# A change to a kernel

A Trainium2 kernel in raw Bass. Each change is traced through the code before it is run; then its result is given, and at the end why.

## The inputs

From the reference program:

~~~python
kernel_name = 'mk_dlrm_tower_d1_rec_r8_5889e6'
~~~

The reference program's inputs, by name, type and shape:

~~~text
dense_ctx: float32 [512, 16]
ids: int32 [512, 32]
tbl_0: float32 [1250, 64]
tbl_1: float32 [1250, 64]
tbl_2: float32 [12500, 64]
tbl_3: float32 [1250, 64]
tbl_4: float32 [12500, 64]
tbl_5: float32 [1250, 64]
tbl_6: float32 [12500, 64]
tbl_7: float32 [1250, 64]
tbl_8: float32 [1000, 64]
tbl_9: float32 [12500, 64]
tbl_10: float32 [125000, 64]
tbl_11: float32 [1250, 64]
tbl_12: float32 [1250, 64]
tbl_13: float32 [12500, 64]
tbl_14: float32 [12500, 64]
tbl_15: float32 [125000, 64]
tbl_16: float32 [1250, 64]
tbl_17: float32 [1000, 64]
tbl_18: float32 [1250, 64]
tbl_19: float32 [125000, 64]
tbl_20: float32 [1250, 64]
tbl_21: float32 [1000, 64]
tbl_22: float32 [1250, 64]
tbl_23: float32 [12500, 64]
tbl_24: float32 [1250, 64]
tbl_25: float32 [1250, 64]
tbl_26: float32 [1250, 64]
tbl_27: float32 [1250, 64]
tbl_28: float32 [1250, 64]
tbl_29: float32 [1250, 64]
tbl_30: float32 [1250, 64]
tbl_31: float32 [1250, 64]
W_top1: float32 [272, 512]
b_top1: float32 [512]
W_top2: float32 [512, 256]
b_top2: float32 [256]
W_top3: float32 [256, 1]
L0_rec_kernel: float32 [64, 496, 64]
L0_rec_W: float32 [256, 496]
L0_rec_b: float32 [256]
~~~

## The kernel

This version passes the check below.

~~~python
from contextlib import ExitStack
import concourse.bass as bass
from concourse import mybir
F32 = mybir.dt.float32
F32R = mybir.dt.float32r
U32 = mybir.dt.uint32
ALU = mybir.AluOpType
ACT = mybir.ActivationFunctionType
P = 128
BATCH = 512
FIELDS = 32
EMB = 64
D1 = 256
CTX = 16
H1, H2 = 512, 256
BT = BATCH // P
CHUNKS = FIELDS // 2
TILES = [(c, i) for c in range(CHUNKS) for i in range(2 * c + 1)]
NT = len(TILES)
GROUPS = NT // 2
COLS = 4
SLOTS = 16
WIN = COLS * SLOTS
WINS = NT // WIN
KS = 8
SLICES = NT // KS
K_RAW = 2
K_RING = 10
POOL_FROM = 16
POOL_LEAD = 40
T_RING = 3
LEAD = 4
E_RING = 3
G_RING = 4
LATE = SLICES - 8
CTX_ROWS = 96
PROD_RING = 4
def pair_index(i, j):
    return i * FIELDS - i * (i + 1) // 2 + (j - i - 1)
def last_group(c):
    return ((c + 1) ** 2 - 1) // 2
def plan():
    steps, slices, chunks = [], 0, 0
    for g in range(GROUPS):
        room = (2 * g - KS) // KS + K_RING
        while chunks < CHUNKS and chunks * chunks - min(LEAD, max(0, 2 * chunks - 2)) <= 2 * g + 1:
            while slices < min(POOL_FROM, room, 2 + 3 * chunks):
                steps.append(("split", slices))
                slices += 1
            steps.append(("fields", chunks))
            chunks += 1
        while slices < SLICES and KS * slices <= 2 * g + 1 + KS:
            steps.append(("split", slices))
            slices += 1
        steps.append(("group", g))
        if g % 4 == 3 and slices < min(SLICES, room, max(POOL_FROM, (2 * g + POOL_LEAD) // KS)):
            steps.append(("split", slices))
            slices += 1
    return steps
def build(nc, ids, tables, kern, w_pairs, b_int, ctx_rows, w_ctx_rows, w1, b1, w2, b2, w3, ident, selector, out):
    steps = plan()
    with ExitStack() as ctx:
        def sb(name, shape, dt=F32):
            return ctx.enter_context(nc.sbuf_tensor(name, shape, dt))
        def sem(name):
            return ctx.enter_context(nc.semaphore(name))
        ids_sb = sb("ids_sb", [P, BT, FIELDS], U32)
        gathered = sb("gathered", [P, G_RING, BT, 2 * EMB])
        x_split = sb("x_split", [P, FIELDS, BATCH], F32R)
        partner = sb("partner", [P, E_RING, BATCH])
        k_raw = sb("k_raw", [P, K_RAW, KS * P])
        k_hi = sb("k_hi", [P, K_RING, KS, P], F32R)
        k_lo = sb("k_lo", [P, K_RING, KS, P], F32R)
        prod = sb("prod", [P, PROD_RING, 2, BATCH])
        pair_sums = sb("pair_sums", [P, WINS, BATCH])
        ident_sb = sb("ident_sb", [P, P])
        sel_sb = sb("sel_sb", [P, 2 * 32 - 2])
        w_pairs_sb = sb("w_pairs_sb", [P, WINS, D1])
        ctx_split = sb("ctx_split", [CTX_ROWS, BATCH], F32R)
        w_ctx_split = sb("w_ctx_split", [CTX_ROWS, H1], F32R)
        w1_sb = gathered[:, 0:2].rearrange("p r t n -> p (r t n)").rearrange("p (k n) -> p k n", n=H1)
        w2_sb = gathered[:, 2:4].rearrange("p r t n -> p (r t n)").rearrange("p (k n) -> p k n", n=H2)
        w3_sb = sb("w3_sb", [P, H2 // P])
        b_int_sb = sb("b_int_sb", [P, D1 // P])
        b1_sb = sb("b1_sb", [P, H1 // P])
        b2_sb = sb("b2_sb", [P, H2 // P])
        y_sb = sb("y_sb", [1, BATCH])
        h1_sb = prod[:, 0:2].rearrange("p a b n -> p (a b) n")
        h2_sb = prod[:, 2]
        ctx_raw, w_ctx_raw = prod[0:CTX_ROWS, 3, 0], prod[0:CTX_ROWS, 3, 1]
        def late(s, n):
            return [k[:, s % K_RING].rearrange("p k m -> p (k m)").rearrange("p (a n) -> p a n", n=n)
                    for k in (k_hi, k_lo)]
        w1_hi, w1_lo = late(LATE, H1)
        wp_hi, wp_lo = late(LATE + 1, D1)
        sums_hi, sums_lo = zip(*(late(LATE + 2 + k, BATCH) for k in range(2)))
        z_hi, z_lo = late(LATE + 4, BATCH)
        t_ps = ctx.enter_context(nc.psum_tensor("t_ps", [P, T_RING, 2, BATCH], F32))
        tp_ps = ctx.enter_context(nc.psum_tensor("tp_ps", [P, BATCH], F32))
        sum_ps = ctx.enter_context(nc.psum_tensor("sum_ps", [P, BATCH], F32))
        ids_in = sem("ids_in")
        ident_in = sem("ident_in")
        top_in = sem("top_in")
        ctx_in = sem("ctx_in")
        ctx_rounded = sem("ctx_rounded")
        ctx_ready = sem("ctx_ready")
        late_rounded = sem("late_rounded")
        late_ready = sem("late_ready")
        last_rounded = sem("last_rounded")
        last_ready = sem("last_ready")
        z_rounded = sem("z_rounded")
        late_in = sem("late_in")
        raw_in = [sem(f"raw_in{r}") for r in range(K_RAW)]
        rows_in = [sem(f"rows_in{r}") for r in range(G_RING)]
        k_rounded = sem("k_rounded")
        k_ready_v = sem("k_ready_v")
        k_ready_p = sem("k_ready_p")
        def wait_split(engine, s):
            if s < POOL_FROM:
                engine.wait_ge(k_ready_v, s + 1)
            else:
                engine.wait_ge(k_ready_p, s - POOL_FROM + 1)
        turned = sem("turned")
        high_ready = sem("high_ready")
        low_ready = sem("low_ready")
        partner_ready = sem("partner_ready")
        t_ready = sem("t_ready")
        prod_ready = sem("prod_ready")
        prod_used = sem("prod_used")
        window_kept = sem("window_kept")
        z_done = sem("z_done")
        z_kept = sem("z_kept")
        h1_done = sem("h1_done")
        h1_kept_a = sem("h1_kept_a")
        h1_kept_v = sem("h1_kept_v")
        h2_done = sem("h2_done")
        h2_kept_a = sem("h2_kept_a")
        h2_kept_v = sem("h2_kept_v")
        y_done = sem("y_done")
        y_kept = sem("y_kept")
        stored = sem("stored")
        block = ctx.enter_context(nc.Block())
        TOP = [(w_pairs_sb[:], w_pairs),
               (w3_sb[:], w3), (b_int_sb[:], b_int), (b1_sb[:], b1), (b2_sb[:], b2)]
        n_top = 16 * len(TOP)
        def late_splits():
            yield w1_hi, w1_lo, w1_sb
            yield wp_hi, wp_lo, w_pairs_sb[:]
            yield sums_hi[0], sums_lo[0], pair_sums[:, 0:2]
            yield sums_hi[1][:, 0:1], sums_lo[1][:, 0:1], pair_sums[:, 2:3]
        @block.sync
        def _(sp):
            sp.dma_start(ids_sb[:], ids.bitcast(U32).rearrange("(t p) f -> p t f", p=P)).then_inc(ids_in, 16)
            sp.dma_start(ident_sb[:], ident).then_inc(ident_in, 16)
            sp.dma_start(sel_sb[:], selector).then_inc(ident_in, 16)
            sp.dma_start(ctx_raw, ctx_rows).then_inc(ctx_in, 16)
            sp.dma_start(w_ctx_raw, w_ctx_rows).then_inc(ctx_in, 16)
            for s in range(SLICES):
                if s >= K_RAW:
                    wait_split(sp, s - K_RAW)
                for half in range(2):
                    sp.dma_start(k_raw[half * EMB:(half + 1) * EMB, s % K_RAW, :],
                                 kern[:, s * KS * P:(s + 1) * KS * P]).then_inc(raw_in[s % K_RAW], 16)
                if s == K_RAW:
                    for dst, src in TOP:
                        sp.dma_start(dst, src).then_inc(top_in, 16)
            sp.wait_ge(turned, CHUNKS)
            sp.dma_start(w1_sb, w1[0:D1].rearrange("(k p) n -> p k n", p=P)).then_inc(late_in, 16)
            sp.dma_start(w2_sb, w2.rearrange("(k p) n -> p k n", p=P)).then_inc(late_in, 16)
            sp.wait_ge(y_kept, 1)
            sp.dma_start(out.rearrange("b a -> a b"), y_sb[:]).then_inc(stored, 16)
            sp.wait_ge(stored, 16)
        @block.gpsimd
        def _(pool):
            pool.wait_ge(ids_in, 16)
            def gather(c):
                if c >= G_RING:
                    pool.wait_ge(turned, c - G_RING + 1)
                for f in range(2):
                    for t in range(BT):
                        pool.indirect_dma_start(
                            gathered[:, c % G_RING, t, f * EMB:(f + 1) * EMB], None, tables[2 * c + f],
                            bass.IndirectOffsetOnAxis(ap=ids_sb[:, t, 2 * c + f:2 * c + f + 1], axis=0),
                        ).then_inc(rows_in[c % G_RING], 16)
            for c in range(G_RING - 1):
                gather(c)
            for kind, n in steps:
                if kind == "fields" and n + G_RING - 1 < CHUNKS:
                    gather(n + G_RING - 1)
                if kind == "split" and n >= POOL_FROM:
                    pool.wait_ge(k_rounded, n + 1)
                    hi = k_hi[:, n % K_RING].rearrange("p k m -> p (k m)")
                    lo = k_lo[:, n % K_RING].rearrange("p k m -> p (k m)")
                    pool.tensor_tensor(lo, k_raw[:, n % K_RAW, :], hi.bitcast(F32), ALU.subtract).then_inc(k_ready_p, 1)
            for n, (hi, lo, whole) in enumerate(late_splits()):
                pool.wait_ge(late_rounded, n + 1)
                pool.tensor_tensor(lo, whole, hi.bitcast(F32), ALU.subtract).then_inc(late_ready, 1)
        @block.tensor
        def _(pe):
            def turn(c):
                if c == 0:
                    pe.wait_ge(ident_in, 32)
                pe.wait_ge(rows_in[c % G_RING], 2 * BT * 16 * (c // G_RING + 1))
                if c >= 1:
                    pe.wait_ge(high_ready, 2 * c)
                for t in range(BT):
                    mm = pe.transpose(tp_ps[:, t * P:(t + 1) * P], gathered[:, c % G_RING, t], ident_sb[:])
                mm.then_inc(turned, 1)
            def products(g):
                if g >= T_RING:
                    pe.wait_ge(prod_ready, g - T_RING + 1)
                for h in range(2):
                    t = 2 * g + h
                    c, i = TILES[t]
                    s, k = t // KS, t % KS
                    if t % KS == 0:
                        wait_split(pe, s)
                    if i == 0 or (i == 1 and h == 0):
                        pe.wait_ge(low_ready, 2 * c + 2)
                    pe.matmul(t_ps[:, g % T_RING, h, :], k_hi[:, s % K_RING, k, :], x_split[:, i, :], start=True, stop=False)
                    mm = pe.matmul(t_ps[:, g % T_RING, h, :], k_lo[:, s % K_RING, k, :], x_split[:, i, :],
                                   start=False, stop=True)
                mm.then_inc(t_ready, 1)
            def reduce(q):
                w, k = q // SLOTS, q % SLOTS
                pe.wait_ge(prod_ready, 2 * q + 2)
                if k == 0 and w >= 1:
                    pe.wait_ge(window_kept, w)
                for j in range(COLS):
                    t = COLS * q + j
                    mm = pe.matmul(sum_ps[32 * j:32 * j + 32, :], sel_sb[:, 30 - 2 * k:62 - 2 * k],
                                   prod[:, (t // 2) % PROD_RING, t % 2, :], start=(k == 0), stop=(k == SLOTS - 1),
                                   tile_position=(0, 32 * j))
                mm.then_inc(prod_used, 1)
            for kind, n in steps:
                if kind == "fields":
                    turn(n)
                if kind == "group":
                    products(n)
                    if n % 2 == 1 and n >= 3:
                        reduce((n - 3) // 2)
            def three(out, w_hi, w_lo, x_hi, x_lo, start, stop):
                pe.matmul(out, w_hi, x_hi, start=start, stop=False)
                pe.matmul(out, w_hi, x_lo, start=False, stop=False)
                return pe.matmul(out, w_lo, x_hi, start=False, stop=stop)
            z_ps = t_ps[:, (GROUPS - 3) % T_RING]
            def z_windows(windows):
                for m in range(D1 // P):
                    for w in windows:
                        cols = slice(m * P, (m + 1) * P)
                        mm = three(z_ps[:, m, :], wp_hi[:, w, cols], wp_lo[:, w, cols], sums_hi[w // 2][:, w % 2, :],
                                   sums_lo[w // 2][:, w % 2, :], start=(w == 0), stop=(w == WINS - 1))
                    if w == WINS - 1:
                        mm.then_inc(z_done, 1)
            pe.wait_ge(late_ready, 4)
            pe.wait_ge(prod_ready, GROUPS - 2)
            z_windows(range(WINS - 1))
            reduce(GROUPS // 2 - 1)
            h1_ps = [t_ps[:, g % T_RING, h, :] for g in (GROUPS - 2, GROUPS - 1) for h in range(2)]
            pe.wait_ge(ctx_ready, 2)
            for n in range(H1 // P):
                pe.matmul(h1_ps[n], w_ctx_split[:, n * P:(n + 1) * P], ctx_split[:], start=True, stop=False)
            pe.wait_ge(last_ready, 1)
            z_windows([WINS - 1])
            for n, m in [(0, 0), (1, 0), (0, 1), (1, 1), (2, 0), (2, 1), (3, 0), (3, 1)]:
                if n == 0:
                    pe.wait_ge(z_kept, m + 1)
                cols = slice(n * P, (n + 1) * P)
                mm = three(h1_ps[n], w1_hi[:, m, cols], w1_lo[:, m, cols], z_hi[:, m, :], z_lo[:, m, :],
                           start=False, stop=(m == 1))
                if m == 1:
                    mm.then_inc(h1_done, 1)
            h2_ps = [tp_ps[:], sum_ps[:]]
            for m in range(H1 // P):
                pe.wait_ge(h1_kept_a if m % 2 == 0 else h1_kept_v, m // 2 + 1)
                for n in range(H2 // P):
                    mm = pe.matmul(h2_ps[n], w2_sb[:, m, n * P:(n + 1) * P], h1_sb[:, m, :],
                                   start=(m == 0), stop=(m == H1 // P - 1))
                    if m == H1 // P - 1:
                        mm.then_inc(h2_done, 1)
            for m in range(H2 // P):
                pe.wait_ge(h2_kept_a if m == 0 else h2_kept_v, 1)
                mm = pe.matmul(z_ps[0:1, 0, :], w3_sb[:, m:m + 1], h2_sb[:, m, :], start=(m == 0),
                               stop=(m == H2 // P - 1))
            mm.then_inc(y_done, 1)
        @block.scalar
        def _(act):
            def keep_window(w):
                act.wait_ge(prod_used, SLOTS * (w + 1))
                act.copy(pair_sums[:, w, :], sum_ps[:]).then_inc(window_kept, 1)
            act.wait_ge(ctx_in, 32)
            act.copy(ctx_split[:], ctx_raw).then_inc(ctx_rounded, 1)
            act.copy(w_ctx_split[:], w_ctx_raw).then_inc(ctx_rounded, 1)
            for kind, n in steps:
                if kind == "split":
                    act.wait_ge(raw_in[n % K_RAW], 32 * (n // K_RAW + 1))
                    if n >= K_RING:
                        act.wait_ge(t_ready, (n - K_RING + 1) * KS // 2)
                    act.copy(k_hi[:, n % K_RING].rearrange("p k m -> p (k m)"), k_raw[:, n % K_RAW, :]).then_inc(k_rounded, 1)
                if kind == "fields":
                    act.wait_ge(turned, n + 1)
                    if n >= E_RING:
                        act.wait_ge(prod_ready, last_group(n - E_RING) + 1)
                    act.copy(partner[:, n % E_RING, :], tp_ps[:]).then_inc(partner_ready, 1)
                    for f in range(2):
                        rows = slice(f * EMB, (f + 1) * EMB)
                        act.copy(x_split[rows, 2 * n + f, :], tp_ps[rows, :]).then_inc(high_ready, 1)
                if kind == "group" and n % 2 == 1 and n >= 3 and (n - 3) // 2 % SLOTS == SLOTS - 1 and n < GROUPS - 1:
                    keep_window((n - 3) // 2 // SLOTS)
                if kind == "group" and n == LATE * KS // 2 + 20:
                    act.wait_ge(late_in, 32)
                    act.wait_ge(top_in, n_top)
                    act.wait_ge(t_ready, (LATE + 5) * KS // 2)
                    for hi, _, whole in late_splits():
                        act.copy(hi, whole).then_inc(late_rounded, 1)
            act.wait_ge(prod_used, SLOTS * WINS)
            act.copy(sums_hi[1][:, 1, :], sum_ps[:]).then_inc(last_rounded, 1)
            for m in range(2):
                act.wait_ge(z_done, m + 1)
                act.activation(z_hi[:, m, :], t_ps[:, (GROUPS - 3) % T_RING, m, :], ACT.Identity,
                               bias=b_int_sb[:, m:m + 1]).then_inc(z_rounded, 1)
            for m in (0, 2):
                act.wait_ge(h1_done, m + 1)
                act.activation(h1_sb[:, m, :], t_ps[:, (GROUPS - 2 + m // 2) % T_RING, m % 2, :], ACT.Relu,
                               bias=b1_sb[:, m:m + 1]).then_inc(h1_kept_a, 1)
            act.wait_ge(h2_done, 1)
            act.activation(h2_sb[:, 0, :], tp_ps[:], ACT.Relu, bias=b2_sb[:, 0:1]).then_inc(h2_kept_a, 1)
            act.wait_ge(y_done, 1)
            act.copy(y_sb[:], t_ps[0:1, (GROUPS - 3) % T_RING, 0, :]).then_inc(y_kept, 1)
        @block.vector
        def _(dve):
            for n, (parts, raw, row) in enumerate([(ctx_split, ctx_raw, 32), (w_ctx_split, w_ctx_raw, 64)]):
                dve.wait_ge(ctx_rounded, n + 1)
                low = parts[row:row + CTX, :]
                dve.tensor_tensor(low, raw[row:row + CTX, :], low.bitcast(F32), ALU.subtract).then_inc(ctx_ready, 1)
            for kind, n in steps:
                if kind == "split" and n < POOL_FROM:
                    dve.wait_ge(k_rounded, n + 1)
                    hi = k_hi[:, n % K_RING].rearrange("p k m -> p (k m)")
                    lo = k_lo[:, n % K_RING].rearrange("p k m -> p (k m)")
                    dve.tensor_tensor(lo, k_raw[:, n % K_RAW, :], hi.bitcast(F32), ALU.subtract).then_inc(k_ready_v, 1)
                if kind == "fields":
                    for f in range(2):
                        dve.wait_ge(high_ready, 2 * n + f + 1)
                        rows, other = slice(f * EMB, (f + 1) * EMB), slice((1 - f) * EMB, (2 - f) * EMB)
                        dve.tensor_tensor(x_split[other, 2 * n + f, :], partner[rows, n % E_RING, :],
                                          x_split[rows, 2 * n + f, :].bitcast(F32), ALU.subtract).then_inc(low_ready, 1)
                if kind == "group":
                    c0, c1 = TILES[2 * n][0], TILES[2 * n + 1][0]
                    dve.wait_ge(t_ready, n + 1)
                    if n >= PROD_RING:
                        dve.wait_ge(prod_used, (n - PROD_RING) // 2 + 1)
                    dve.wait_ge(partner_ready, c1 + 1)
                    a, b = c0 % E_RING, c1 % E_RING
                    q = partner[:, a:a + 1, :].broadcast_to([P, 2, BATCH])
                    if b == a + 1:
                        q = partner[:, a:b + 1, :]
                    if b < a:
                        q = partner[:, ::-(E_RING - 1), :]
                    dve.tensor_tensor(prod[:, n % PROD_RING], t_ps[:, n % T_RING], q, ALU.mult).then_inc(prod_ready, 1)
            dve.wait_ge(last_rounded, 1)
            dve.tensor_tensor(sums_lo[1][:, 1, :], sum_ps[:], sums_hi[1][:, 1, :].bitcast(F32),
                              ALU.subtract).then_inc(last_ready, 1)
            dve.wait_ge(top_in, n_top)
            for m in range(2):
                dve.wait_ge(z_rounded, m + 1)
                dve.scalar_tensor_tensor(out=z_lo[:, m, :], in0=t_ps[:, (GROUPS - 3) % T_RING, m, :],
                                         scalar=b_int_sb[:, m:m + 1], in1=z_hi[:, m, :].bitcast(F32), op0=ALU.add,
                                         op1=ALU.subtract).then_inc(z_kept, 1)
            for m in (1, 3):
                dve.wait_ge(h1_done, m + 1)
                dve.tensor_scalar(h1_sb[:, m, :], t_ps[:, (GROUPS - 2 + m // 2) % T_RING, m % 2, :], b1_sb[:, m:m + 1],
                                  0.0, ALU.add, ALU.max).then_inc(h1_kept_v, 1)
            dve.wait_ge(h2_done, 2)
            dve.tensor_scalar(h2_sb[:, 1, :], sum_ps[:], b2_sb[:, 1:2], 0.0, ALU.add, ALU.max).then_inc(h2_kept_v, 1)
def kernel(**inputs):
    import numpy as np
    import concourse.bacc as bacc
    from concourse.bass_utils import run_bass_kernel_spmd
    kern = np.asarray(inputs["L0_rec_kernel"])
    w = np.asarray(inputs["L0_rec_W"])
    kern_tiles = np.zeros((EMB, NT, 2, EMB), kern.dtype)
    w_pairs = np.zeros((P, WINS, D1), w.dtype)
    for t, (c, i) in enumerate(TILES):
        for h in range(2):
            j = 2 * c + h
            if i < j:
                kern_tiles[:, t, h, :] = kern[:, pair_index(i, j), :].T
                q, k = t // COLS, t // COLS % SLOTS
                w_pairs[32 * (t % COLS) + 2 * k + h, q // SLOTS, :] = w[:, pair_index(i, j)]
    def three_times(rows):
        out = np.zeros((CTX_ROWS, rows.shape[1]), rows.dtype)
        for k in range(3):
            out[32 * k:32 * k + CTX] = rows
        return out
    selector = np.zeros((P, 62), np.float32)
    selector[0:EMB, 30] = 1
    selector[EMB:P, 31] = 1
    arrays = {
        "ids": np.asarray(inputs["ids"]),
        **{f"tbl_{f}": np.asarray(inputs[f"tbl_{f}"]) for f in range(FIELDS)},
        "kern": kern_tiles.reshape(EMB, NT * P),
        "w_pairs": w_pairs,
        "b_int": np.asarray(inputs["L0_rec_b"]).reshape(-1, P).T,
        "ctx_rows": three_times(np.asarray(inputs["dense_ctx"]).T),
        "w_ctx_rows": three_times(np.asarray(inputs["W_top1"])[D1:]),
        "w1": np.asarray(inputs["W_top1"]),
        "b1": np.asarray(inputs["b_top1"]).reshape(-1, P).T,
        "w2": np.asarray(inputs["W_top2"]),
        "b2": np.asarray(inputs["b_top2"]).reshape(-1, P).T,
        "w3": np.asarray(inputs["W_top3"]).reshape(-1, P).T,
        "ident": np.eye(P, dtype=np.float32),
        "selector": selector,
    }
    nc = bacc.Bacc("TRN2", target_bir_lowering=False, num_devices=1)
    arrays = {f"in_{name}": np.ascontiguousarray(a) for name, a in arrays.items()}
    aps = {name[3:]: nc.dram_tensor(name, a.shape, mybir.dt.from_np(a.dtype), kind="ExternalInput").ap()
           for name, a in arrays.items()}
    tables = [aps.pop(f"tbl_{f}") for f in range(FIELDS)]
    out = nc.dram_tensor("out_y", (BATCH, 1), F32, kind="ExternalOutput").ap()
    build(nc, tables=tables, out=out, **aps)
    return run_bass_kernel_spmd(nc, [arrays], core_ids=[0]).results[0]["out_y"]
~~~

## The check

Each version is built for the chip and then run in the instruction-level simulator with its race detector on. The run must end, and the outputs must be finite and agree with the reference within bounds. A version can fail by a data race, a semaphore race, a deadlock, NaN or inf, wrong values, a read of memory that it has not written, or a refusal by the build. The simulator fills memory that was never written with NaN and refuses most reads of bytes that still belong to an earlier tile.

## Change 1, to the kernel above

~~~diff
--- before.py
+++ after.py
@@ -4,6 +4,7 @@
 F32 = mybir.dt.float32
 F32R = mybir.dt.float32r
 U32 = mybir.dt.uint32
+I32 = mybir.dt.int32
 ALU = mybir.AluOpType
 ACT = mybir.ActivationFunctionType
 P = 128
@@ -15,6 +16,12 @@
 H1, H2 = 512, 256
 BT = BATCH // P
 CHUNKS = FIELDS // 2
+CHUNK_ORDER = [0, 1, 8, 2, 10, 3, 4, 5, 6, 7, 9, 11, 12, 13, 14, 15]
+FIELD = [2 * k + f for k in CHUNK_ORDER for f in range(2)]
+ONE_HOT = (0, 2, 4)
+FIELDS_FIRST = [0, 2, 1]
+V_ROWS = 125
+OH_RING = 4
 TILES = [(c, i) for c in range(CHUNKS) for i in range(2 * c + 1)]
 NT = len(TILES)
 GROUPS = NT // 2
@@ -25,7 +32,7 @@
 KS = 8
 SLICES = NT // KS
 K_RAW = 2
-K_RING = 10
+K_RING = 8
 POOL_FROM = 16
 POOL_LEAD = 40
 T_RING = 3
@@ -37,17 +44,21 @@
 PROD_RING = 4
 def pair_index(i, j):
     return i * FIELDS - i * (i + 1) // 2 + (j - i - 1)
+GATHERED = [c for c in range(CHUNKS) if c not in ONE_HOT]
+FIELDS_ORDER = FIELDS_FIRST + [c for c in range(CHUNKS) if c not in FIELDS_FIRST]
 def last_group(c):
     return ((c + 1) ** 2 - 1) // 2
 def plan():
     steps, slices, chunks = [], 0, 0
     for g in range(GROUPS):
         room = (2 * g - KS) // KS + K_RING
-        while chunks < CHUNKS and chunks * chunks - min(LEAD, max(0, 2 * chunks - 2)) <= 2 * g + 1:
+        while chunks < CHUNKS and (chunks < len(FIELDS_FIRST) or
+                                   chunks * chunks - min(LEAD, max(0, 2 * chunks - 2)) <= 2 * g + 1):
             while slices < min(POOL_FROM, room, 2 + 3 * chunks):
                 steps.append(("split", slices))
                 slices += 1
-            steps.append(("fields", chunks))
+            c = FIELDS_ORDER[chunks]
+            steps.append(("one_hot" if c in ONE_HOT else "fields", c))
             chunks += 1
         while slices < SLICES and KS * slices <= 2 * g + 1 + KS:
             steps.append(("split", slices))
@@ -57,7 +68,7 @@
             steps.append(("split", slices))
             slices += 1
     return steps
-def build(nc, ids, tables, kern, w_pairs, b_int, ctx_rows, w_ctx_rows, w1, b1, w2, b2, w3, ident, selector, out):
+def build(nc, ids, ids_t, iota, pick, tables, kern, w_pairs, b_int, ctx_rows, w_ctx_rows, w1, b1, w2, b2, w3, ident, selector, out):
     steps = plan()
     with ExitStack() as ctx:
         def sb(name, shape, dt=F32):
@@ -66,6 +77,11 @@
             return ctx.enter_context(nc.semaphore(name))
         ids_sb = sb("ids_sb", [P, BT, FIELDS], U32)
         gathered = sb("gathered", [P, G_RING, BT, 2 * EMB])
+        table_raw = sb("table_raw", [V_ROWS, 2, 10 * EMB])
+        table_split = sb("table_split", [V_ROWS, 2, 10, 2 * EMB], F32R)
+        one_hot = sb("one_hot", [V_ROWS, OH_RING, BATCH], F32R)
+        iota_sb = sb("iota_sb", list(iota.shape))
+        pick_sb = sb("pick_sb", [P, 3 * EMB], F32R)
         x_split = sb("x_split", [P, FIELDS, BATCH], F32R)
         partner = sb("partner", [P, E_RING, BATCH])
         k_raw = sb("k_raw", [P, K_RAW, KS * P])
@@ -73,6 +89,7 @@
         k_lo = sb("k_lo", [P, K_RING, KS, P], F32R)
         prod = sb("prod", [P, PROD_RING, 2, BATCH])
         pair_sums = sb("pair_sums", [P, WINS, BATCH])
+        ids_raw, ids_f = pair_sums[0:V_ROWS, 0:2].bitcast(I32), pair_sums[0:V_ROWS, 2:4]
         ident_sb = sb("ident_sb", [P, P])
         sel_sb = sb("sel_sb", [P, 2 * 32 - 2])
         w_pairs_sb = sb("w_pairs_sb", [P, WINS, D1])
@@ -84,9 +101,9 @@
         b_int_sb = sb("b_int_sb", [P, D1 // P])
         b1_sb = sb("b1_sb", [P, H1 // P])
         b2_sb = sb("b2_sb", [P, H2 // P])
-        y_sb = sb("y_sb", [1, BATCH])
         h1_sb = prod[:, 0:2].rearrange("p a b n -> p (a b) n")
-        h2_sb = prod[:, 2]
+        h2_sb, y_sb = prod[:, 2], prod[0:1, 3, 0]
+        pick_raw = prod[:, 2, 0, 0:3 * EMB]
         ctx_raw, w_ctx_raw = prod[0:CTX_ROWS, 3, 0], prod[0:CTX_ROWS, 3, 1]
         def late(s, n):
             return [k[:, s % K_RING].rearrange("p k m -> p (k m)").rearrange("p (a n) -> p a n", n=n)
@@ -102,6 +119,8 @@
         ident_in = sem("ident_in")
         top_in = sem("top_in")
         ctx_in = sem("ctx_in")
+        pick_in = sem("pick_in")
+        pick_ready = sem("pick_ready")
         ctx_rounded = sem("ctx_rounded")
         ctx_ready = sem("ctx_ready")
         late_rounded = sem("late_rounded")
@@ -121,6 +140,36 @@
             else:
                 engine.wait_ge(k_ready_p, s - POOL_FROM + 1)
         turned = sem("turned")
+        table_in = [sem(f"table_in{k}") for k in range(2)]
+        table_rounded = sem("table_rounded")
+        table_ready = sem("table_ready")
+        one_hot_ready = sem("one_hot_ready")
+        one_hot_used = sem("one_hot_used")
+        rows_picked = sem("rows_picked")
+        x_kept = sem("x_kept")
+        small, before = [], 0
+        for c in [c for c in FIELDS_ORDER if c in ONE_HOT]:
+            for f in range(2):
+                per = tables[FIELD[2 * c + f]].shape[0] // V_ROWS
+                small.append((FIELD[2 * c + f], per, 0 if per == 10 else 10, before))
+                before += per
+        def small_of(c, f):
+            return 2 * [c for c in FIELDS_ORDER if c in ONE_HOT].index(c) + f
+        def wait_bank(engine, c):
+            k = FIELDS_ORDER.index(c)
+            if k >= 1:
+                last = FIELDS_ORDER[k - 1]
+                if last in ONE_HOT:
+                    engine.wait_ge(partner_ready, k)
+                else:
+                    engine.wait_ge(high_ready, 2 * GATHERED.index(last) + 2)
+        def wait_x(engine, c):
+            gathered_by = len([a for a in GATHERED if a <= c])
+            picked_by = len([a for a in ONE_HOT if a <= c])
+            if gathered_by:
+                engine.wait_ge(low_ready, 2 * gathered_by)
+            if picked_by:
+                engine.wait_ge(x_kept, 2 * picked_by)
         high_ready = sem("high_ready")
         low_ready = sem("low_ready")
         partner_ready = sem("partner_ready")
@@ -155,7 +204,23 @@
             sp.dma_start(sel_sb[:], selector).then_inc(ident_in, 16)
             sp.dma_start(ctx_raw, ctx_rows).then_inc(ctx_in, 16)
             sp.dma_start(w_ctx_raw, w_ctx_rows).then_inc(ctx_in, 16)
+            sp.dma_start(iota_sb[:], iota).then_inc(pick_in, 16)
+            sp.dma_start(pick_raw, pick).then_inc(pick_in, 16)
+            def load_small(k):
+                field, per, _, _ = small[k]
+                if k >= 2:
+                    sp.wait_ge(table_ready, k - 1)
+                sp.dma_start(table_raw[:, k % 2, 0:per * EMB],
+                             tables[field].rearrange("(p r) e -> p (r e)", r=per)).then_inc(table_in[k % 2], 16)
+                if k >= 2:
+                    sp.wait_ge(one_hot_ready, small[k - 1][3])
+                sp.dma_start(ids_raw[:, k % 2, :], ids_t[field:field + 1, :].broadcast_to([V_ROWS, BATCH])
+                             ).then_inc(table_in[k % 2], 16)
+            load_small(0)
+            load_small(1)
             for s in range(SLICES):
+                if s >= 1 and s + 1 < len(small):
+                    load_small(s + 1)
                 if s >= K_RAW:
                     wait_split(sp, s - K_RAW)
                 for half in range(2):
@@ -164,29 +229,30 @@
                 if s == K_RAW:
                     for dst, src in TOP:
                         sp.dma_start(dst, src).then_inc(top_in, 16)
-            sp.wait_ge(turned, CHUNKS)
+            sp.wait_ge(turned, len(GATHERED))
             sp.dma_start(w1_sb, w1[0:D1].rearrange("(k p) n -> p k n", p=P)).then_inc(late_in, 16)
             sp.dma_start(w2_sb, w2.rearrange("(k p) n -> p k n", p=P)).then_inc(late_in, 16)
             sp.wait_ge(y_kept, 1)
-            sp.dma_start(out.rearrange("b a -> a b"), y_sb[:]).then_inc(stored, 16)
+            sp.dma_start(out.rearrange("b a -> a b"), y_sb).then_inc(stored, 16)
             sp.wait_ge(stored, 16)
         @block.gpsimd
         def _(pool):
             pool.wait_ge(ids_in, 16)
-            def gather(c):
-                if c >= G_RING:
-                    pool.wait_ge(turned, c - G_RING + 1)
+            def gather(n):
+                if n >= G_RING:
+                    pool.wait_ge(turned, n - G_RING + 1)
                 for f in range(2):
+                    field = FIELD[2 * GATHERED[n] + f]
                     for t in range(BT):
                         pool.indirect_dma_start(
-                            gathered[:, c % G_RING, t, f * EMB:(f + 1) * EMB], None, tables[2 * c + f],
-                            bass.IndirectOffsetOnAxis(ap=ids_sb[:, t, 2 * c + f:2 * c + f + 1], axis=0),
-                        ).then_inc(rows_in[c % G_RING], 16)
-            for c in range(G_RING - 1):
-                gather(c)
+                            gathered[:, n % G_RING, t, f * EMB:(f + 1) * EMB], None, tables[field],
+                            bass.IndirectOffsetOnAxis(ap=ids_sb[:, t, field:field + 1], axis=0),
+                        ).then_inc(rows_in[n % G_RING], 16)
+            for n in range(G_RING - 1):
+                gather(n)
             for kind, n in steps:
-                if kind == "fields" and n + G_RING - 1 < CHUNKS:
-                    gather(n + G_RING - 1)
+                if kind == "fields" and GATHERED.index(n) + G_RING - 1 < len(GATHERED):
+                    gather(GATHERED.index(n) + G_RING - 1)
                 if kind == "split" and n >= POOL_FROM:
                     pool.wait_ge(k_rounded, n + 1)
                     hi = k_hi[:, n % K_RING].rearrange("p k m -> p (k m)")
@@ -198,14 +264,28 @@
         @block.tensor
         def _(pe):
             def turn(c):
-                if c == 0:
-                    pe.wait_ge(ident_in, 32)
-                pe.wait_ge(rows_in[c % G_RING], 2 * BT * 16 * (c // G_RING + 1))
-                if c >= 1:
-                    pe.wait_ge(high_ready, 2 * c)
+                n = GATHERED.index(c)
+                pe.wait_ge(rows_in[n % G_RING], 2 * BT * 16 * (n // G_RING + 1))
+                wait_bank(pe, c)
                 for t in range(BT):
-                    mm = pe.transpose(tp_ps[:, t * P:(t + 1) * P], gathered[:, c % G_RING, t], ident_sb[:])
+                    mm = pe.transpose(tp_ps[:, t * P:(t + 1) * P], gathered[:, n % G_RING, t], ident_sb[:])
                 mm.then_inc(turned, 1)
+            def pick_rows(c):
+                wait_bank(pe, c)
+                for f in range(2):
+                    k = small_of(c, f)
+                    _, per, _, first = small[k]
+                    pe.wait_ge(table_ready, k + 1)
+                    if f == 1:
+                        pe.wait_ge(x_kept, k)
+                    for r in range(per):
+                        pe.wait_ge(one_hot_ready, first + r + 1)
+                        pe.matmul(tp_ps[:], table_split[:, k % 2, r, :], one_hot[:, (first + r) % OH_RING, :],
+                                  start=(r == 0), stop=(r == per - 1)).then_inc(one_hot_used, 1)
+                pe.wait_ge(x_kept, k + 1)
+                pe.matmul(tp_ps[:], pick_sb[:, EMB:3 * EMB], x_split[:, 2 * c, :], start=True, stop=False)
+                pe.matmul(tp_ps[:], pick_sb[:, 0:2 * EMB], x_split[:, 2 * c + 1, :], start=False,
+                          stop=True).then_inc(rows_picked, 1)
             def products(g):
                 if g >= T_RING:
                     pe.wait_ge(prod_ready, g - T_RING + 1)
@@ -216,7 +296,7 @@
                     if t % KS == 0:
                         wait_split(pe, s)
                     if i == 0 or (i == 1 and h == 0):
-                        pe.wait_ge(low_ready, 2 * c + 2)
+                        wait_x(pe, c)
                     pe.matmul(t_ps[:, g % T_RING, h, :], k_hi[:, s % K_RING, k, :], x_split[:, i, :], start=True, stop=False)
                     mm = pe.matmul(t_ps[:, g % T_RING, h, :], k_lo[:, s % K_RING, k, :], x_split[:, i, :],
                                    start=False, stop=True)
@@ -232,9 +312,13 @@
                                    prod[:, (t // 2) % PROD_RING, t % 2, :], start=(k == 0), stop=(k == SLOTS - 1),
                                    tile_position=(0, 32 * j))
                 mm.then_inc(prod_used, 1)
+            pe.wait_ge(ident_in, 32)
+            pe.wait_ge(pick_ready, 1)
             for kind, n in steps:
                 if kind == "fields":
                     turn(n)
+                if kind == "one_hot":
+                    pick_rows(n)
                 if kind == "group":
                     products(n)
                     if n % 2 == 1 and n >= 3:
@@ -288,6 +372,8 @@
             def keep_window(w):
                 act.wait_ge(prod_used, SLOTS * (w + 1))
                 act.copy(pair_sums[:, w, :], sum_ps[:]).then_inc(window_kept, 1)
+            act.wait_ge(pick_in, 32)
+            act.copy(pick_sb[:], pick_raw).then_inc(pick_ready, 1)
             act.wait_ge(ctx_in, 32)
             act.copy(ctx_split[:], ctx_raw).then_inc(ctx_rounded, 1)
             act.copy(w_ctx_split[:], w_ctx_raw).then_inc(ctx_rounded, 1)
@@ -297,11 +383,29 @@
                     if n >= K_RING:
                         act.wait_ge(t_ready, (n - K_RING + 1) * KS // 2)
                     act.copy(k_hi[:, n % K_RING].rearrange("p k m -> p (k m)"), k_raw[:, n % K_RAW, :]).then_inc(k_rounded, 1)
+                if kind == "one_hot":
+                    for f in range(2):
+                        k = small_of(n, f)
+                        _, per, _, first = small[k]
+                        act.wait_ge(table_in[k % 2], 32 * (k // 2 + 1))
+                        if k >= 2:
+                            act.wait_ge(one_hot_used, small[k - 1][3])
+                        act.copy(ids_f[:, k % 2, :], ids_raw[:, k % 2, :])
+                        act.copy(table_split[:, k % 2, 0:per, 0:EMB],
+                                 table_raw[:, k % 2, 0:per * EMB].rearrange("p (r e) -> p r e", e=EMB)
+                                 ).then_inc(table_rounded, 1)
+                    for f in range(2):
+                        k = small_of(n, f)
+                        act.wait_ge(one_hot_used, small[k][3] + small[k][1])
+                        act.copy(x_split[:, 2 * n + f, :], tp_ps[:]).then_inc(x_kept, 1)
+                    act.wait_ge(rows_picked, small_of(n, 1) // 2 + 1)
                 if kind == "fields":
-                    act.wait_ge(turned, n + 1)
+                    act.wait_ge(turned, GATHERED.index(n) + 1)
+                if kind in ("fields", "one_hot"):
                     if n >= E_RING:
                         act.wait_ge(prod_ready, last_group(n - E_RING) + 1)
                     act.copy(partner[:, n % E_RING, :], tp_ps[:]).then_inc(partner_ready, 1)
+                if kind == "fields":
                     for f in range(2):
                         rows = slice(f * EMB, (f + 1) * EMB)
                         act.copy(x_split[rows, 2 * n + f, :], tp_ps[rows, :]).then_inc(high_ready, 1)
@@ -326,7 +430,7 @@
             act.wait_ge(h2_done, 1)
             act.activation(h2_sb[:, 0, :], tp_ps[:], ACT.Relu, bias=b2_sb[:, 0:1]).then_inc(h2_kept_a, 1)
             act.wait_ge(y_done, 1)
-            act.copy(y_sb[:], t_ps[0:1, (GROUPS - 3) % T_RING, 0, :]).then_inc(y_kept, 1)
+            act.copy(y_sb, t_ps[0:1, (GROUPS - 3) % T_RING, 0, :]).then_inc(y_kept, 1)
         @block.vector
         def _(dve):
             for n, (parts, raw, row) in enumerate([(ctx_split, ctx_raw, 32), (w_ctx_split, w_ctx_raw, 64)]):
@@ -339,9 +443,24 @@
                     hi = k_hi[:, n % K_RING].rearrange("p k m -> p (k m)")
                     lo = k_lo[:, n % K_RING].rearrange("p k m -> p (k m)")
                     dve.tensor_tensor(lo, k_raw[:, n % K_RAW, :], hi.bitcast(F32), ALU.subtract).then_inc(k_ready_v, 1)
+                if kind == "one_hot":
+                    for f in range(2):
+                        k = small_of(n, f)
+                        _, per, column, first = small[k]
+                        dve.wait_ge(table_rounded, k + 1)
+                        dve.tensor_tensor(table_split[:, k % 2, 0:per, EMB:],
+                                          table_raw[:, k % 2, 0:per * EMB].rearrange("p (r e) -> p r e", e=EMB),
+                                          table_split[:, k % 2, 0:per, 0:EMB].bitcast(F32),
+                                          ALU.subtract).then_inc(table_ready, 1)
+                        for r in range(per):
+                            if first + r >= OH_RING:
+                                dve.wait_ge(one_hot_used, first + r - OH_RING + 1)
+                            dve.tensor_scalar(one_hot[:, (first + r) % OH_RING, :], ids_f[:, k % 2, :],
+                                              iota_sb[:, column + r:column + r + 1], None,
+                                              ALU.is_equal).then_inc(one_hot_ready, 1)
                 if kind == "fields":
                     for f in range(2):
-                        dve.wait_ge(high_ready, 2 * n + f + 1)
+                        dve.wait_ge(high_ready, 2 * GATHERED.index(n) + f + 1)
                         rows, other = slice(f * EMB, (f + 1) * EMB), slice((1 - f) * EMB, (2 - f) * EMB)
                         dve.tensor_tensor(x_split[other, 2 * n + f, :], partner[rows, n % E_RING, :],
                                           x_split[rows, 2 * n + f, :].bitcast(F32), ALU.subtract).then_inc(low_ready, 1)
@@ -350,7 +469,7 @@
                     dve.wait_ge(t_ready, n + 1)
                     if n >= PROD_RING:
                         dve.wait_ge(prod_used, (n - PROD_RING) // 2 + 1)
-                    dve.wait_ge(partner_ready, c1 + 1)
+                    dve.wait_ge(partner_ready, FIELDS_ORDER.index(c1) + 1)
                     a, b = c0 % E_RING, c1 % E_RING
                     q = partner[:, a:a + 1, :].broadcast_to([P, 2, BATCH])
                     if b == a + 1:
@@ -385,9 +504,11 @@
         for h in range(2):
             j = 2 * c + h
             if i < j:
-                kern_tiles[:, t, h, :] = kern[:, pair_index(i, j), :].T
+                a, b = FIELD[i], FIELD[j]
+                pair = pair_index(min(a, b), max(a, b))
+                kern_tiles[:, t, h, :] = kern[:, pair, :].T if a < b else kern[:, pair, :]
                 q, k = t // COLS, t // COLS % SLOTS
-                w_pairs[32 * (t % COLS) + 2 * k + h, q // SLOTS, :] = w[:, pair_index(i, j)]
+                w_pairs[32 * (t % COLS) + 2 * k + h, q // SLOTS, :] = w[:, pair]
     def three_times(rows):
         out = np.zeros((CTX_ROWS, rows.shape[1]), rows.dtype)
         for k in range(3):
@@ -396,7 +517,13 @@
     selector = np.zeros((P, 62), np.float32)
     selector[0:EMB, 30] = 1
     selector[EMB:P, 31] = 1
+    row_numbers = [np.arange(V_ROWS)[:, None] * per + np.arange(per) for per in (10, 8)]
+    pick = np.zeros((P, 3 * EMB), np.float32)
+    pick[np.arange(P), EMB + np.arange(P) % EMB] = 1
     arrays = {
+        "ids_t": np.asarray(inputs["ids"]).T,
+        "iota": np.concatenate(row_numbers, axis=1).astype(np.float32),
+        "pick": pick,
         "ids": np.asarray(inputs["ids"]),
         **{f"tbl_{f}": np.asarray(inputs[f"tbl_{f}"]) for f in range(FIELDS)},
         "kern": kern_tiles.reshape(EMB, NT * P),
~~~

### Trace

1. Hunks, in order.
   - Constants: `I32`, `CHUNK_ORDER`, `FIELD`, `ONE_HOT`, `FIELDS_FIRST`, `V_ROWS = 125`, `OH_RING = 4`; `K_RING` goes from 10 to 8.
   - `plan()`: the first three chunks are forced in at g = 0 in the order 0, 2, 1; a new step kind `one_hot` appears.
   - `build`: takes `ids_t`, `iota`, `pick`; new tiles `table_raw`, `table_split`, `one_hot`, `iota_sb`, `pick_sb`.
   - `ids_raw` and `ids_f` alias `pair_sums`; `y_sb` and `pick_raw` alias `prod`.
   - New semaphores: `pick_in`, `pick_ready`, `table_in[2]`, `table_rounded`, `table_ready`, `one_hot_ready`, `one_hot_used`, `rows_picked`, `x_kept`; helpers `small`, `wait_bank`, `wait_x`.
   - Sync queue: `load_small(0)` and `load_small(1)` ahead of the slice loop, `load_small(s + 1)` inside it; the `turned` count shrinks.
   - Pool: gathers are numbered by `GATHERED`.
   - Tensor: `turn` is renumbered, `pick_rows` is added, the waits on `ident_in` and `pick_ready` are hoisted.
   - Scalar: pick copy, one-hot step, changed `fields` waits, final copy to the aliased `y_sb`.
   - Vector: low table halves, one-hot compares, new indices for `high_ready` and `partner_ready`.
   - Host: pair permutation, three new arrays.

2. Space, in bytes per partition. ids_sb 512, gathered 8192, table_raw 5120, table_split 10240, one_hot 8192, iota 72, pick_sb 768 give 33096. x_split 65536, partner 6144, k_raw 8192 give 112968. k_hi and k_lo at 8 slots add 65536, giving 178504. prod 16384, pair_sums 8192, ident 512, sel 248, w_pairs 4096, both ctx tiles 4096 give 212032. The four small weight and bias tiles add 40: 212072. The Trainium skill's SBUF page gives about 208 KiB usable, which is 212992. Padding small tiles to 32 bytes adds about 120. It fits, narrowly.

3. `K_RING = 8` and the late aliases. SLICES = 32, LATE = 24, so late slots 24 to 28 map to 0 to 4. Are they overwritten by a later slice? The next tenant of slot 0 would be slice 32, which does not exist. The late rounding waits `act.wait_ge(t_ready, (LATE + 5) * KS // 2)` = 116, the end of slice 28. These slots are free by then.

4. `plan()` by hand at g = 0. `room = (0 - 8) // 8 + 8` = 7. With chunks = 0 the inner bound is `min(16, 7, 2 + 0)` = 2, so the list begins ("split", 0), ("split", 1), ("one_hot", 0). With chunks = 1 the bound is 5: splits 2, 3, 4, then ("one_hot", 2). With chunks = 2 the bound is 7: splits 5, 6, then ("fields", 1). Chunk 3 needs 9 - 4 = 5 <= 1, which is false, so the groups begin.

5. Operands of the new instructions. `table_split`, `one_hot` and `pick_sb` are F32R and are written by ScalarE or VectorE before the matmuls read them. The one-hot matmul has K = 125, M = 128 and N = 512 fp32, one bank. `tensor_scalar` takes its scalar from `iota_sb[:, column + r:column + r + 1]`, a [125, 1] operand. The `ids_t` DMA repeats a source row, which the DMA page allows ("A source may repeat"). `ids.bitcast(U32)` keeps the shape in the passing code, so the ids are 4 bytes wide. Nothing here is refused on the printed lines.

6. Who fills `iota_sb` and `pick_raw`? Both DMAs increment `pick_in`; ScalarE executes `act.wait_ge(pick_in, 32)` first. VectorE reads `iota_sb` only after `table_rounded`, which ScalarE raises later in its program. Group 2 of VectorE overwrites `prod[:, 2]` only after `t_ready`, which TensorE reaches after `pe.wait_ge(pick_ready, 1)`. Both close.

7. Slot reuse for k >= 2. ScalarE overwrites `ids_f[k % 2]` and `table_split[k % 2]` after `act.wait_ge(one_hot_used, small[k - 1][3])`, which counts every matmul of table k - 2. The sync queue overwrites `table_raw[k % 2]` after `table_ready` reaches k - 1, which follows both readers of table k - 2. The `ids_f` copy has no increment of its own; the next ScalarE copy raises `table_rounded`, and the Trainium skill's ScalarE page does not spell out completion order between the two, only a strict FIFO queue. This is left as a small doubt.

8. The order of the sync queue against ScalarE. The sync lines are:
   `load_small(0)`, `load_small(1)`, then for each s `if s >= 1 and s + 1 < len(small): load_small(s + 1)`, and only afterwards the `k_raw` DMAs of slice s. Three one-hot chunks with two fields each give `len(small)` = 6.
   - s = 0: no table load; both halves of slice 0 go out, and `raw_in[0]` reaches 32.
   - s = 1: 2 < 6, so `load_small(2)` runs first. Inside it, k = 2 executes `sp.wait_ge(table_ready, k - 1)`, a wait for 1. The slice 1 DMAs stand behind it.

   Question: can `table_ready` reach 1 without slice 1? Its only increment is VectorE's subtract in a `one_hot` step, after `dve.wait_ge(table_rounded, k + 1)`. `table_rounded` comes only from ScalarE's `one_hot` step.

9. ScalarE, in the order of step 4. After the pick and ctx copies, all fed by earlier DMAs, it takes ("split", 0): `act.wait_ge(raw_in[0], 32)` passes. It then takes ("split", 1): `act.wait_ge(raw_in[n % K_RAW], 32 * (n // K_RAW + 1))` is `raw_in[1]` >= 32. The only sources of `raw_in[1]` are odd slices, and the first is slice 1, behind the sync wait. ("one_hot", 0) comes after this split, so `table_rounded` stays 0.

   The cycle is: sync waits for `table_ready` 1; VectorE would need `table_rounded` 1; ScalarE waits for `raw_in[1]` 32; `raw_in[1]` needs sync. VectorE finishes split 0 and also waits at split 1 for `k_rounded` 2.

10. Could another engine or preload break the cycle? `load_small(0)` and `load_small(1)` only raise `table_in[0]` and `table_in[1]`, which ScalarE has not reached. The pool queue issues its three initial gathers, which feed `rows_in`. TensorE passes `ident_in` and `pick_ready`, enters `pick_rows(0)`, where `wait_bank` waits for nothing, and stops at `pe.wait_ge(table_ready, 1)`. No queue can raise `raw_in[1]` or `table_rounded`. The cycle depends on program order alone, so timing does not change it.

11. Remaining places, briefly. The tp_ps handover: `pick_rows` for f = 1 waits `x_kept` k, and the pick matmuls wait `x_kept` k + 1, so the bank is read before it is rewritten. `wait_bank` for chunk 1 waits `partner_ready` 2, and for chunk 3 `high_ready` 2, matching `GATHERED` = [1, 3, 5, ...]. `FIELDS_ORDER.index(c1) + 1` gives 3 for chunk 1, the third partner write. `y_sb` reuses `prod[0:1, 3, 0]`, written after `y_done`, long after the last reduction. In the host part, transposing only where `a < b` matches swapping the two fields of a pair where `a > b`.

12. Weighing. The unsignalled `ids_f` copy is only a doubt, and the space total is tight but within the limit. The cycle of steps 8 and 9 is certain on every schedule and is met within the first two splits, before any product is formed. The forecast is a deadlock: sync held at `table_ready` 1, ScalarE at `raw_in[1]` 32.

Verdict before the run: it deadlocks (chance of passing: 3 in 100).

### Result

The version deadlocked.

~~~text
DeadlockException: Deadlock detected!
simulate(): machine quiescent with 28 timeline(s) still parked — deadlock:
  core 0 I-1885: parked on SemWait { wait: SyncWait { sync_type: semaphore, id: 115, ant_name: Some("raw_in1"), wait_mode: sem_ge_imm, wait_value: Some(32), wait_reg: None }, receive_overhead_ns: 8 }
  core 0 I-2111: parked on SemWait { wait: SyncWait { sync_type: semaphore, id: 120, ant_name: Some("k_rounded"), wait_mode: sem_ge_imm, wait_value: Some(2), wait_reg: None }, receive_overhead_ns: 7 }
[cut]
~~~

## Trying a fix

Steps 8 and 9 found this fault: the printed lines show ScalarE's `raw_in1` at 32 and VectorE's `k_rounded` at 2; the rest is cut. A repair must put slices 1 and 4 before tables 2 and 4, since ("one_hot", 2) follows split 4.

~~~diff
--- before.py
+++ after.py
@@ -220,6 +220,6 @@
             load_small(1)
             for s in range(SLICES):
-                if s >= 1 and s + 1 < len(small):
-                    load_small(s + 1)
+                if s >= 3 and s - 1 < len(small):
+                    load_small(s - 1)
                 if s >= K_RAW:
                     wait_split(sp, s - K_RAW)
~~~

Tables 2 and 3 now load before slices 3 and 4 and need only ("one_hot", 0), behind splits 0 and 1. Tables 4 and 5 load before slices 5 and 6 and need ("one_hot", 2), behind split 4. ("one_hot", 4) comes at group 6, after both. No space or count changes. The risk is a race or a wrong value that the early deadlock hid, such as the `ids_f` copy without an increment; the recount of the rings finds none. Chance of passing: 83 in 100.

The patched version passed the check.

The pass confirms that the deadlock is gone and that the hidden race or wrong value did not show in the simulator; the patched version was not run on a chip. The patch cures the fault. It gives up some lead of the table loads over the slices, and `s - 1` stays tied by hand to the plan. "A repair must put slices 1 and 4 before tables 2 and 4" is too strong: table loads on a queue of their own would not hold the slices back.

## Why change 1 failed

The rule comes from the code: a queue runs its waits in program order, so a DMA placed behind a wait cannot feed that wait. Before the change, the only wait in the sync queue's slice loop was `wait_split(sp, s - K_RAW)`, which asks for a slice that the same queue has already loaded.

A chip would hang too: the Trainium skill's page on debugging hangs names an unsatisfiable set of semaphore waits as a cause, and no timing breaks this one. Not run on a chip.

The trace in hindsight. The forecast was right, and by the right cause. Steps 8 and 9 decided it, on the plan order of step 4.

Step 1 says "the waits on `ident_in` and `pick_ready` are hoisted": only `ident_in` moved, while `pick_ready` is new. Step 7 points to the ScalarE page for the strict FIFO queue; the TensorE and PSUM pages are where it stands.

The byte total of step 2 recounts to 212072, and no refusal came, so the space doubt is settled. The `ids_f` copy without its own increment stays in the patched version, which passed in the simulator; for a chip that doubt remains open.

To carry over. When new loads with their own waits are put into a DMA queue's loop, walk that queue beside the consumer's step order and check that each wait can be met without any load that stands behind it in that queue.
